# A change to a kernel

A Trainium2 kernel in Tile for eight cores. Each change is traced through the code before it is run; then its result is given, and at the end why.

## The inputs

From the reference program:

~~~python
kernel_name = 'mk_conv_seq_d2_conv_nchw256_7ca1c2'
~~~

The reference program's inputs, by name, type and shape, before any split over the cores:

~~~text
x: bfloat16 [4, 256, 64, 64]
L0_conv_w1: bfloat16 [16, 256]
L0_conv_b1: bfloat16 [16]
L1_conv_weights: bfloat16 [256, 256, 3, 3]
L1_conv_gamma: bfloat16 [256]
L1_conv_beta: bfloat16 [256]
~~~

## The kernel

This version passes the check below.

~~~python
import numpy as np
import ml_dtypes
from concourse import mybir
import concourse.bass as bass
from concourse.libnrt import PhysicalAddress, get_dma_mask_from_physical, logical_to_physical_core_id
BF = mybir.dt.bfloat16
F16 = mybir.dt.float16
F32 = mybir.dt.float32
I32 = mybir.dt.int32
A = mybir.ActivationFunctionType
OP = mybir.AluOpType
AX = mybir.AxisListType
ET = mybir.EngineType
G = [list(range(8))]
NB = 256
XW = 264
SH = 1024.0
RMAX = 240.0
JO = [0, 7, 1, 2, 3, 4, 5, 6]
def input_shard_spec():
    return {"x": (("core_a", "core_b"), None, None, None),
            "L1_conv_weights": (("core_a", "core_b", "hbm"), None, None, None)}
def _consts_16():
    c = np.zeros((128, 518), np.float32)
    for r in range(4):
        c[32 * r + 16, 516] = SH
        for k in range(16):
            c[k, 32 * r + k] = 1.0
            c[k, 128 + 32 * r + 16] = -1.0 / SH
            c[32 * r + k, 256 + 32 * r + 16] = -1.0 / SH
            c[k, 384 + 32 * r + k] = 1.0
            c[32 * r + k, 512 + r] = 1.0
            c[32 * r + k, 517] = 1.0
    return c.astype(np.float16)
def _consts_f():
    selneg = np.zeros((128, 128), np.float32)
    keepc = np.ones((128, 1), np.float32)
    for r in range(4):
        selneg[:, 32 * r + 16] = -1.0 / SH
        keepc[32 * r + 16] = 0.0
    own = np.zeros((128, 4), np.float32)
    for r in range(4):
        own[32 * r:32 * r + 16, r] = 1.0
    return np.concatenate([np.eye(128, dtype=np.float32), selneg, keepc, own], axis=1)
def _masks():
    m = np.zeros((8, 128, 2), np.float32)
    for p in range(8):
        m[p, :, 0] = p % 2
        m[p, :, 1] = 1 - p % 2
    return m
def kernel(tc, ins, outs):
    nc = tc.nc
    x, w1, b1 = ins["x"], ins["L0_conv_w1"], ins["L0_conv_b1"]
    wts, gam, bet = ins["L1_conv_weights"], ins["L1_conv_gamma"], ins["L1_conv_beta"]
    out = outs[0]
    cid = nc.inline_tensor(np.eye(128, dtype=np.float32).astype(ml_dtypes.bfloat16), name="cid")
    csel = nc.inline_tensor(_consts_16(), name="csel")
    cstf = nc.inline_tensor(_consts_f(), name="cstf")
    msk = nc.inline_tensor(_masks(), name="msk")
    pid = nc.partition_id()
    h = pid % 2
    with tc.sbuf_pool(name="main", bufs=1) as P:
        ATc = tc.sbuf_pool(name="att", bufs=1)
        AT = ATc.__enter__()
        Qc = tc.sbuf_pool(name="rot", bufs=2)
        Q = Qc.__enter__()
        w1t = AT.tile([16, 256], BF, name="w1t")
        b1t = AT.tile([16, 1], BF, name="b1t")
        identb = AT.tile([128, 128], BF, name="identb")
        cs16 = AT.tile([128, 518], F16, name="cs16")
        cf = AT.tile([128, 261], F32, name="cf")
        g4 = P.tile([128, 2, 4], BF, name="g4")
        mk = P.tile([128, 2], F32, name="mk")
        xb = AT.tile([128, 2, 4096], BF, name="xb")
        wb = AT.tile([32, 2304], BF, name="wb")
        nc.scalar.dma_start(out=identb[:], in_=cid[:, :])
        nc.scalar.dma_start(out=w1t[:], in_=w1[:, :])
        nc.scalar.dma_start(out=cs16[:], in_=csel[:, :])
        nc.scalar.dma_start(out=b1t[:], in_=b1[:].rearrange("(k o) -> k o", o=1))
        xf = x[0].rearrange("(a p) h w -> p a (h w)", p=128)
        def load_x(lo, n):
            off = (h * 2048 + lo) if lo < 2048 else (2048 - h * 2048 + (lo - 2048))
            nc.sync.dma_start(out=xb[:, :, lo:lo + n], in_=xf[:, :, bass.ds(off, n)])
        load_x(0, 512)
        load_x(512, 512)
        load_x(1024, 1024)
        load_x(2048, 1024)
        load_x(3072, 1024)
        nc.sync.dma_start(out=cf[:], in_=cstf[:, :])
        nc.sync.dma_start(out=wb[:], in_=wts.rearrange("o i a b -> o (i a b)"))
        ident = identb[:]
        repq, selj, seld, rep16 = cs16[:, 0:128], cs16[:, 128:256], cs16[:, 256:384], cs16[0:16, 384:512]
        blk, bcol, frow = cs16[:, 512:516], cs16[:, 516:517], cs16[:, 517:518]
        identf, selneg, keep = cf[:, 0:128], cf[:, 128:256], cf[:, 256:257]
        FQ = AT.tile([128, 512], F16, name="FQ")
        b1h = AT.tile([16, 1], F16, name="b1h")
        FS = AT.tile([128, 2, 512], F16, name="FS")
        FM = AT.tile([128, 2048], F16, name="FM")
        sq = AT.tile([128, 2, 512], BF, name="sq")
        xT = AT.tile([128, 32, XW], BF, name="xT")
        ws = AT.tile([128, 6, 3, 32], BF, name="ws")
        wu = AT.tile([128, 6, 32], BF, name="wu")
        Uo = AT.tile([128, 6, 4, 32], BF, name="Uo")
        Ur = AT.tile([128, 8, 24, 32], BF, name="Ur")
        U = P.tile([128, 6, 4, 256], BF, name="U")
        V = P.tile([128, 4, 2, 34, 32], BF, name="V")
        w1z = AT.tile([128, 2, 32], BF, name="w1z")
        bS = AT.tile([128, 1], F32, name="bS")
        rmx = AT.tile([128, 1], F32, name="rmx")
        rall = AT.tile([1, 1], F32, name="rall")
        apad = P.tile([128, 2, 34, 66], BF, name="apad")
        warm = AT.tile([128, 512], BF, name="warm")
        epst = P.tile([128, 1], F32, name="epst")
        tw = P.tile([128, 1], F32, name="tw")
        MS = tc.manual_schedule(engines={ET.PE, ET.Activation, ET.DVE})
        MS.__enter__()
        nc.vector.memset(warm[:], 0.0)
        nc.vector.memset(w1z[:], 0.0)
        nc.gpsimd.memset(FM[:, 512:2048], 0.0)
        nc.gpsimd.memset(xT[:, :, 256:257], 10.0)
        for c in range(2):
            nc.gpsimd.memset(apad[:, c, :, 0:1], 0.0)
            nc.gpsimd.memset(apad[:, c, :, 65:66], 0.0)
        nc.gpsimd.memset(epst[:], 1e-5)
        Sc = tc.psum_pool(name="psm", bufs=1)
        S = Sc.__enter__()
        with tc.psum_pool(name="ps0", bufs=1) as S0:
            nc.scalar.activation(tw[:], warm[:, 0:1], A.Exp)
            pf = [S.tile([128, 512], F32, name=f"pf{g}", tag=f"acc{g}") for g in range(2)]
            for i in range(7):
                pd = S0.tile([128, 512], F32, name="pd", tag="px", bufs=3)
                nc.tensor.matmul(pd[:], lhsT=warm[:, 0:128], rhs=warm[:], start=True, stop=True)
            pw = S0.tile([128, 512], F32, name="pw", tag="px", bufs=3)
            pwv = pw[:].bitcast(BF)[:, 0:32].rearrange("p (c k) -> p c k", c=2)
            for c in range(2):
                nc.tensor.transpose(pwv[:, c, :], w1t[:, c * 128:(c + 1) * 128], identb[0:16, 0:16])
            nc.vector.tensor_copy(w1z[:, :, 0:16], pwv)
            nc.vector.tensor_copy(b1h[:], b1t[:])
            def fmat(g):
                for c in range(2):
                    for r in range(4):
                        q = 4 * g + r
                        nc.tensor.matmul(pf[g][32 * r:32 * r + 32, :], lhsT=w1z[:, c, :], rhs=xb[:, c, q * 512:(q + 1) * 512],
                                         start=(c == 0), stop=(c == 1), tile_position=(0, 32 * r))
                nc.scalar.activation(FS[:, g, :], pf[g][:], A.Identity, bias=bS[:])
                nc.vector.tensor_tensor(sq[:, g, :], FS[:, g, :], FS[:, g, :], op=OP.mult)
            pxs = {}
            def evac(q):
                nc.vector.tensor_copy(xT[:, 4 * q:4 * q + 4, 0:256], pxs[q])
            def xtr(q, act):
                px = S0.tile([128, 512], F32, name="px", tag="px", bufs=3) if q < 4 else S.tile([128, 512], F32, name="pt", tag="pt", bufs=2)
                pxv = px[:].bitcast(BF).rearrange("p (i c) -> p i c", c=256)
                for i in range(4):
                    for c in range(2):
                        o = q * 512 + i * 128
                        nc.tensor.transpose(pxv[:, i, c * 128:(c + 1) * 128], xb[:, c, o:o + 128], ident)
                pxs[q] = pxv
                if q > 5:
                    return
                if act:
                    nc.scalar.copy(xT[:, 4 * q:4 * q + 4, 0:256], pxv)
                else:
                    nc.vector.tensor_copy(xT[:, 4 * q:4 * q + 4, 0:256], pxv)
            def late_loads():
                for t in range(2):
                    for k, src in enumerate((gam, bet)):
                        nc.sync.dma_start(out=g4[64 * t:64 * t + 64, k, :], in_=src[:].rearrange("(q p) -> p q", p=64), allow_slow_non_contiguous=True)
                nc.sync.dma_start(out=mk[:], in_=msk[bass.ds(pid, 1)].rearrange("a p f -> (a p) f"))
            xtr(0, True)
            pb = S0.tile([128, 512], F32, name="pb", tag="px", bufs=3)
            nc.tensor.matmul(pb[:, 0:1], lhsT=rep16, rhs=b1h[:], start=True, stop=True)
            nc.vector.tensor_tensor(bS[:], pb[:, 0:1], bcol, op=OP.add)
            xtr(1, False)
            fmat(0)
            xtr(2, True)
            xtr(3, False)
            pm = S0.tile([128, 512], F32, name="pm", tag="pm")
            nc.tensor.matmul(pm[:], lhsT=repq, rhs=FS[:, 0, :], start=True, stop=False)
            nc.tensor.matmul(pm[:], lhsT=selj, rhs=sq[:, 0, :], start=False, stop=True)
            nc.scalar.copy(FM[:, 0:512], pm[:])
            pq = S.tile([128, 512], F32, name="pt", tag="pt", bufs=2)
            nc.tensor.matmul(pq[:], lhsT=seld, rhs=sq[:, 0, :], start=True, stop=True)
            nc.vector.scalar_tensor_tensor(FQ[:], FS[:, 0, :], frow, pq[:], op0=OP.mult, op1=OP.add)
            for q in (3, 1, 2):
                for r in range(4):
                    nc.sync.dma_start(out=FM[32 * r:32 * r + 17, q * 512:(q + 1) * 512], in_=FQ[32 * q:32 * q + 17, :])
            late_loads()
            xtr(4, True)
            fmat(1)
            xtr(5, False)
            rp = S.tile([128, 512], F32, name="rp", tag="acc0")
            def rmm(g):
                for i in range(4):
                    nc.tensor.matmul(rp[:, (4 * g + i) * 4:(4 * g + i + 1) * 4], lhsT=sq[:, g, i * 128:(i + 1) * 128], rhs=blk, start=True, stop=True)
            rmm(0)
        x1 = P.tile([128, 2, 2048], BF, name="x1")
        x1g = P.tile([128, 4, 2, 512], BF, name="x1g")
        x1b = P.tile([128, 4, 2, 512], F32, name="x1b")
        xsy = P.tile([128, 4], F32, name="xsy")
        st = P.tile([128, 4, 8], F32, name="st")
        bnd = P.tile([128, 2, 64], BF, name="bnd")
        hal = P.tile([128, 8, 128], BF, name="hal")
        al = P.tile([32, 1], F32, name="al")
        alg = P.tile([32, 8, 1], F32, name="alg")
        al4 = P.tile([128, 4], F32, name="al4")
        na2 = P.tile([128, 4], F32, name="na2")
        ag = P.tile([128, 4], F32, name="ag")
        bt = P.tile([128, 4], F32, name="bt")
        NG = 32
        if True:
            SEc = tc.psum_pool(name="pse", bufs=1)
            SE = SEc.__enter__()
            accs = {}
            dls = {}
            def energy_mm(g, e, p):
                j, gg = JO[g // 4], g % 4
                for s in range(2):
                    for r in range(4):
                        nc.tensor.matmul(e[:, r, s * 256:(s + 1) * 256], lhsT=FS[32 * r:32 * r + 17, s, gg * 128:(gg + 1) * 128],
                                         rhs=FM[32 * r:32 * r + 17, j * NB:(j + 1) * NB], start=True, stop=True, tile_position=(32 * r, 0))
                nc.scalar.activation(p[:], e[:], A.Exp)
            def energy(g):
                e = SE.tile([128, 4, 512], F32, name="e", tag="e")
                p = Q.tile([128, 4, 512], BF, name="p", tag="p")
                energy_mm(g, e, p)
                last["e"] = e
                return p
            last = {}
            def av(g, p, t):
                ji, gg = g // 4, g % 4
                if gg == 0 and t == 0:
                    accs[ji] = [S.tile([128, 512], F32, name=f"acc{u}", tag=f"acc{u}") for u in range(2)]
                    dls[ji] = Q.tile([128, 2, 256], BF, name="dl", tag="dl")
                n = 0
                for s in range(2):
                    for r in range(4):
                        nc.tensor.matmul(accs[ji][t][:, 0:257], lhsT=p[:, r, s * 256 + t * 128:s * 256 + (t + 1) * 128],
                                         rhs=xT[:, s * 16 + 4 * r + gg, 0:257], start=(gg == 0 and n == 0), stop=(gg == 3 and n == 7))
                        n += 1
                if gg == 3:
                    rr = Q.tile([128, 1], F32, name="rr", tag="rr")
                    nc.vector.reciprocal(rr[:], accs[ji][t][:, 256:257])
                    nc.vector.tensor_scalar(dls[ji][:, t, :], accs[ji][t][:, 0:256], rr[:], None, op0=OP.mult)
            def winograd_in(rows, eng):
                ev0, od0 = apad[:, :, rows, 0:64:2], apad[:, :, rows, 1:65:2]
                ev1, od1 = apad[:, :, rows, 2:66:2], apad[:, :, rows, 3:66:2]
                eng.tensor_tensor(V[:, 0, :, rows, :], ev0, ev1, op=OP.subtract)
                eng.tensor_tensor(V[:, 1, :, rows, :], od0, ev1, op=OP.add)
                eng.tensor_tensor(V[:, 2, :, rows, :], ev1, od0, op=OP.subtract)
                eng.tensor_tensor(V[:, 3, :, rows, :], od0, od1, op=OP.subtract)
            def post(ji):
                j = JO[ji]
                pt = S.tile([128, 512], F32, name="pt", tag="pt", bufs=2)
                pv = pt[:].bitcast(BF)[:, 0:512].rearrange("p (c n) -> p c n", c=2)
                for t in range(2):
                    for c in range(2):
                        nc.tensor.transpose(pv[:, c, t * 128:(t + 1) * 128], dls[ji][:, t, c * 128:(c + 1) * 128], ident)
                xs = x1[:, :, j * NB:(j + 1) * NB]
                nc.vector.tensor_tensor(xs, pv, xb[:, :, j * NB:(j + 1) * NB], op=OP.add)
                for c in range(2):
                    nc.scalar.activation(apad[:, c, 1 + 4 * j:5 + 4 * j, 1:65], x1[:, c, j * NB:(j + 1) * NB].rearrange("p (a b) -> p a b", b=64), A.Sign)
                winograd_in(slice(1 + 4 * j, 5 + 4 * j), nc.vector)
                t, o = (j // 2) % 2, (j % 2) * 256
                for hh in range(2):
                    nc.sync.dma_start(out=x1g[64 * t:64 * t + 64, hh:4:2, j // 4, o:o + 256], in_=x1[64 * hh:64 * hh + 64, :, j * NB:(j + 1) * NB])
                if ji == 1:
                    nc.gpsimd.tensor_copy(bnd[:], apad[:, :, bass.ds(32 - 31 * h, 1), 1:65].rearrange("p c a f -> p c (a f)"))
                    with tc.collective(replica_groups=G, shared_outs=[hal[:]], sems=32) as cc:
                        inc = cc.remote_dma_broadcast_einops(hal[:], bnd[:].rearrange("p a b -> p (a b)"), remote_sem=cc.sems[0], repeat="R p f -> S p R f")
                        cc.wait_inc(cc.sems[0], inc, acquire=[hal[:]])
                    hv = hal[:, bass.ds((pid // 2) * 2 + 1 - h, 1), :].rearrange("p a (c f) -> p (a c) f", c=2)
                    nc.gpsimd.tensor_scalar(apad[:, :, 0, 1:65], hv, mk[:, 0:1], None, op0=OP.mult)
                    nc.gpsimd.tensor_scalar(apad[:, :, 33, 1:65], hv, mk[:, 1:2], None, op0=OP.mult)
                    winograd_in(slice(0, 1), nc.gpsimd)
                    winograd_in(slice(33, 34), nc.gpsimd)
            def wown():
                pt = S.tile([128, 512], F32, name="pt", tag="acc1")
                pv = pt[:].bitcast(BF)[:, 0:576].rearrange("p (k o) -> p k o", o=32)
                for k in range(18):
                    src = wb[:, (k // 9) * 1152:(k // 9 + 1) * 1152].rearrange("p (c t) -> p c t", t=9)[:, :, k % 9]
                    nc.tensor.transpose(pv[:, k, :], src, identb[0:32, 0:32])
                nc.scalar.activation(ws[:].rearrange("p a t o -> p (a t) o"), pv, A.Sign)
            if True:
                prev = energy(0)
                xtr(6, False)
                rmm(1)
                nc.vector.tensor_reduce(rmx[:], rp[:, 0:32], axis=AX.X, op=OP.max)
                evac(6)
                nc.tensor.transpose(rp[0:1, 128:256], rmx[:], identf)
                nc.vector.tensor_reduce(rall[:], rp[0:1, 128:256], axis=AX.X, op=OP.max)
                xtr(7, False)
                evac(7)
                wown()
                rv = nc.values_load(rall[0:1, 0:1].bitcast(I32), skip_runtime_bounds_check_because="compare only")
                with tc.If(rv > int(np.float32(RMAX).view(np.int32)), preferred_fallthrough_block=False):
                    e0 = last["e"]
                    with tc.For_i(0, 16) as t:
                        mx = Q.tile([128, 8], F32, name="mx")
                        fz = Q.tile([128, 4, 128], F16, name="fz")
                        cols = bass.ds(t * 128, 128)
                        for b in range(8):
                            g, r = b // 4, b % 4
                            if g == 0:
                                nc.vector.tensor_scalar(fz[:, r, :], FM[:, cols], cf[:, 257 + r:258 + r], None, op0=OP.mult)
                            nc.tensor.matmul(e0[:, r, :], lhsT=fz[:, r, :], rhs=FS[:, g, :], start=True, stop=True)
                            nc.vector.tensor_reduce(mx[:, b:b + 1], e0[:, r, :], axis=AX.X, op=OP.max)
                        m1 = Q.tile([128, 1], F32, name="m1")
                        nc.vector.tensor_reduce(m1[:], mx[:], axis=AX.X, op=OP.max)
                        mr = Q.tile([128, 128], F32, name="mr")
                        nc.vector.tensor_scalar(mr[:], selneg, m1[:], None, op0=OP.mult)
                        nc.tensor.matmul(e0[:, 0, 0:128], lhsT=mr[:], rhs=identf, start=True, stop=True)
                        nc.vector.scalar_tensor_tensor(FM[:, cols], FM[:, cols], keep, e0[:, 0, 0:128], op0=OP.mult, op1=OP.add)
                    energy_mm(0, e0, prev)
                def alpha():
                    nc.vector.tensor_reduce(al[:], wb[:], axis=AX.X, op=OP.add, apply_absolute_value=True)
                    with tc.collective(replica_groups=G, shared_outs=[alg[:]], sems=2, stream="alpha") as cc:
                        inc = cc.remote_dma_broadcast_einops(alg[:], al[:], remote_sem=cc.sems[0], repeat="R p f -> S p R f")
                        cc.wait_inc(cc.sems[0], inc, acquire=[alg[:]])
                    for t in range(2):
                        for hh in range(2):
                            nc.sync.dma_start(out=al4[64 * t + 32 * hh:64 * t + 32 * hh + 32, :], in_=alg[:, hh:8:2, 0], allow_slow_non_contiguous=True)
                def alpha2():
                    nc.vector.tensor_scalar(al4[:], al4[:], 0.5 / 2304.0, None, op0=OP.mult)
                    nc.vector.tensor_tensor(ag[:], al4[:], g4[:, 0, :], op=OP.mult)
                    nc.vector.tensor_tensor(na2[:], al4[:], al4[:], op=OP.mult)
                    nc.vector.tensor_copy(bt[:], g4[:, 1, :])
                def winograd_w():
                    nc.gpsimd.tensor_tensor(wu[:], ws[:, :, 0, :], ws[:, :, 2, :], op=OP.add)
                    nc.gpsimd.tensor_tensor(Uo[:, :, 1, :], wu[:], ws[:, :, 1, :], op=OP.add)
                    nc.gpsimd.tensor_tensor(Uo[:, :, 2, :], wu[:], ws[:, :, 1, :], op=OP.subtract)
                    nc.gpsimd.tensor_tensor(Uo[:, :, 0, :], ws[:, :, 0, :], ws[:, :, 0, :], op=OP.add)
                    nc.gpsimd.tensor_tensor(Uo[:, :, 3, :], ws[:, :, 2, :], ws[:, :, 2, :], op=OP.add)
                    with tc.collective(replica_groups=G, shared_outs=[Ur[:]], sems=2, stream="wts") as cc:
                        inc = cc.remote_dma_broadcast_einops(Ur[:].rearrange("p r a o -> p r (a o)"), Uo[:].rearrange("p a j o -> p (a j o)"), remote_sem=cc.sems[0], repeat="R p f -> S p R f")
                        cc.wait_inc(cc.sems[0], inc, acquire=[Ur[:]])
                    Uv = U[:].rearrange("p a j (r o) -> p r (a j) o", r=8)
                    for r in range(8):
                        nc.gpsimd.tensor_copy(Uv[:, r], Ur[:, r])
                for g in range(1, NG + 1):
                    nxt = energy(g) if g < NG else None
                    if g == NG - 1:
                        nc.scalar.activation(tw[:], epst[:], A.Sqrt)
                    av(g - 1, prev, 0)
                    if (g - 1) % 4 == 0 and g > 1:
                        post((g - 1) // 4 - 1)
                    if g == 2:
                        alpha()
                    if g == 14:
                        alpha2()
                    if g == 29:
                        for q in range(4):
                            nc.gpsimd.tensor_scalar(x1b[:, q, 0, :], x1g[:, q, 0, :], bt[:, q:q + 1], None, op0=OP.add)
                    if g == 31:
                        nc.vector.tensor_copy(xsy[:], x1b[:, :, 0, 0])
                    if g == 1:
                        winograd_w()
                    av(g - 1, prev, 1)
                    prev = nxt
                SEc.__exit__(None, None, None)
                SBc = tc.psum_pool(name="psb", bufs=1)
                SB = SBc.__enter__()
                zt = P.tile([128, 4, 2, 512], F16, name="zt")
                junk = P.tile([128, 256], BF, name="junk")
                cur = {}
                def banks(s):
                    if s == 0:
                        return [SB.tile([128, 512], F32, name="m", tag=f"m{i}")[:, 0:256] for i in range(4)]
                    return [S.tile([128, 512], F32, name="m", tag=t, bufs=b)[:, 0:256] for t, b in (("acc0", 1), ("acc1", 1), ("pt", 2), ("pt", 2))]
                def comp(q, s, i):
                    if i == 0:
                        cur["m"] = banks(s)
                        cur["cc"] = P.tile([128, 2, 256], F16, name="cc", tag="cc", bufs=2)
                        cur["ab"] = P.tile([128, 2, 256], F16, name="ab", tag="ab", bufs=2)
                    mt, cc_, ab = cur["m"], cur["cc"], cur["ab"]
                    zv = zt[:, q, s, :].rearrange("p (n e) -> p e n", e=2)
                    n, j = 0, (1, 2, 0, 3)[i]
                    for c in range(2):
                        for dy in range(3):
                            for t in range(2):
                                r0 = 16 * s + 8 * t + dy
                                nc.tensor.matmul(mt[i][64 * t:64 * t + 64, :], lhsT=U[:, 3 * c + dy, j, q * 64:(q + 1) * 64],
                                                 rhs=V[:, j, c, r0:r0 + 8, :].rearrange("p a b -> p (a b)"), start=(n == 0), stop=(n == 5), tile_position=(0, 64 * t))
                            n += 1
                    if i < 2:
                        nc.scalar.copy(cc_[:, i, :], mt[i])
                    if i == 1:
                        nc.vector.tensor_tensor(ab[:, 0, :], cc_[:, 0, :], cc_[:, 1, :], op=OP.add)
                        nc.vector.tensor_tensor(ab[:, 1, :], cc_[:, 0, :], cc_[:, 1, :], op=OP.subtract)
                    if i >= 2:
                        e = i - 2
                        k = 2 * s + e
                        nc.vector.scalar_tensor_tensor(zv[:, e], ab[:, e, :], 1.0, mt[i], op0=OP.mult, op1=OP.add if e == 0 else OP.subtract,
                                                       accum_out=st[:, q, k:k + 1])
                        if k == 3:
                            nc.vector.scalar_tensor_tensor(junk[:], zv[:, e], 1.0 / 16384.0, zv[:, e], op0=OP.mult, op1=OP.mult, accum_out=st[:, q, 4 + k:5 + k])
                        else:
                            nc.scalar.activation(junk2[:], zv[:, e], A.Square, scale=1.0 / 128.0, accum_out=st[:, q, 4 + k:5 + k])
                    if (s, i) == (1, 1):
                        nc.scalar.activation(x1b[:, q, 1, :], x1g[:, q, 1, :], A.Identity, bias=bt[:, q:q + 1])
                fo = P.tile([128, 4, 2, 512], BF, name="fo")
                junk2 = P.tile([128, 256], BF, name="junk2")
                comp(0, 0, 0)
                post(7)
        Qc.__exit__(None, None, None)
        ATc.__exit__(None, None, None)
        with tc.sbuf_pool(name="tail", bufs=1) as TL:
            gat = TL.tile([128, 4, 7, 2, 512], BF, name="gat")
            ov = out[:].rearrange("b (q p) (e s t y) w -> q t p s b e (y w)", q=4, e=2, s=2, t=2)
            def conv(q, steps):
                for s in range(2):
                    for i in range(4):
                        if (q, s, i) != (0, 0, 0):
                            comp(q, s, i)
                        if steps and (s, i) in steps:
                            steps[(s, i)]()
                sg = P.tile([128, 2, 8, 8], F32, name=f"sg{q}")
                with tc.collective(replica_groups=G, shared_outs=[sg[:]], sems=1, stream=f"st{q}") as cc:
                    inc = cc.remote_dma_broadcast_einops(sg[:, 0], st[:, q, :], remote_sem=cc.sems[0], repeat="R p f -> S p R f")
                    for t in range(2):
                        inc += cc.remote_dma_broadcast_einops(sg[64 * t:64 * t + 64, 1], st[64 - 64 * t:128 - 64 * t, q, :], remote_sem=cc.sems[0], repeat="R p f -> S p R f")
                    cc.wait_inc(cc.sems[0], inc, acquire=[sg[:]])
                return finish_steps(q, sg)
            def finish_steps(q, sg):
                sm = P.tile([128, 2], F32, name=f"sm{q}")
                nm = P.tile([128, 1], F32, name=f"nm{q}")
                u = P.tile([128, 1], F32, name=f"u{q}")
                w = P.tile([128, 1], F32, name=f"w{q}")
                def fin(s):
                    nc.vector.scalar_tensor_tensor(fo[:, q, s, :], zt[:, q, s, :], u[:], x1b[:, q, s, :], op0=OP.mult, op1=OP.add)
                def norm():
                    nc.vector.tensor_reduce(sm[:], sg[:].rearrange("p a r (k e) -> p k (a r) e", k=2), axis=AX.XY, op=OP.add)
                    nc.vector.tensor_scalar(w[:], sm[:, 0:1], sm[:, 0:1], -1.0 / 16384.0 ** 2, op0=OP.mult, op1=OP.mult)
                    nc.vector.tensor_scalar(w[:], w[:], sm[:, 1:2], 0.0, op0=OP.add, op1=OP.max)
                    nc.scalar.activation(u[:], w[:], A.Sqrt, scale=na2[:, q:q + 1], bias=epst[:])
                    nc.vector.tensor_scalar(nm[:], sm[:, 0:1], -1.0 / 16384.0, None, op0=OP.mult)
                def affine():
                    zq = zt[:, q].rearrange("p s f -> p (s f)")
                    nc.vector.tensor_scalar(zq, zq, nm[:], None, op0=OP.add)
                    nc.vector.reciprocal(u[:], u[:])
                    nc.vector.tensor_tensor(u[:], u[:], ag[:, q:q + 1], op=OP.mult)
                    fin(0)
                    fin(1)
                    send(q)
                return {(0, 1): norm, (0, 3): affine}
            sends = []
            def send(q):
                with tc.collective(replica_groups=G, shared_outs=[gat[:, q]], sems=5, stream=f"send{q}") as cc:
                    sends.append(cc)
                    for arm in tc.SwitchCoreId([ET.Pool, ET.SP], n=256):
                        r = arm.logical % 8
                        dst = logical_to_physical_core_id(arm.logical - r, arm.node_id_4, trn_type="TRN2")
                        pa = PhysicalAddress.from_phys(dst, node_id=arm.node_id_4)
                        if r != 0:
                            mask = get_dma_mask_from_physical(arm.pa.phys, dst)
                            n = bin(mask).count("1")
                            for k in range(4):
                                s, ps = k // 2, slice(64 * (k % 2), 64 * (k % 2) + 64)
                                cc.remote_dma(gat[ps, q, r - 1, s], fo[ps, q, s], remote_sem=cc.sems[k], pid=pa.pnc, routing_id=pa.rid, dma_engine_mask=mask, local_sem=cc.sems[4])
                            for k in ((), (0,), (1,), (2, 3))[q]:
                                sends[k].wait_inc(sends[k].sems[4], 4 * n, acquire_for_writing=[fo[:, k]], block_collective=True)
                            continue
                        tot = sum(bin(get_dma_mask_from_physical(logical_to_physical_core_id(arm.logical + k, arm.node_id_4, trn_type="TRN2"), dst)).count("1") for k in range(1, 8))
                        for s in range(2) if q in (0, 3) else (slice(0, 2),):
                            for t in range(2):
                                nc.sync.dma_start(out=ov[q, t, :, s, 0, 0], in_=fo[64 * t:64 * t + 64, q, s])
                        cc.wait_entry_barrier(synchronizes=[gat[:, q]])
                        for k in range(4):
                            s, t = k // 2, k % 2
                            ps = slice(64 * t, 64 * t + 64)
                            cc.wait_inc(cc.sems[k], tot, acquire=[gat[ps, q, :, s]])
                            nc.sync.dma_start(out=ov[q, t, :, s, :, 1], in_=gat[ps, q, 0:7:2, s])
                            nc.sync.dma_start(out=ov[q, t, :, s, 1:4, 0], in_=gat[ps, q, 1:7:2, s])
            steps = None
            for q in range(4):
                steps = conv(q, steps)
            for k in ((0, 1), (0, 3)):
                steps[k]()
        SBc.__exit__(None, None, None)
        Sc.__exit__(None, None, None)
        MS.__exit__(None, None, None)
~~~

## The check

Each version is built for the chip and then run in the instruction-level simulator with its race detector on. The run must end, and the outputs must be finite and agree with the reference within bounds. A version can fail by a data race, a semaphore race, a deadlock, NaN or inf, wrong values, a read of memory that it has not written, or a refusal by the build. The simulator fills memory that was never written with NaN and refuses most reads of bytes that still belong to an earlier tile. Tile gives a tile its slot at its first write; tiles of one tag take their slots in the order in which the code first writes them, while other ready work may be reordered; a deadlock over slots is found when the kernel is built.

## Change 1, to the kernel above

~~~diff
--- before.py
+++ after.py
@@ -16,6 +16,7 @@
 XW = 264
 SH = 1024.0
 RMAX = 240.0
+PERM = (1, 2, 3, 4, 0, 5)
 JO = [0, 7, 1, 2, 3, 4, 5, 6]
 def input_shard_spec():
     return {"x": (("core_a", "core_b"), None, None, None),
@@ -99,11 +100,11 @@
         sq = AT.tile([128, 2, 512], BF, name="sq")
         xT = AT.tile([128, 32, XW], BF, name="xT")
         ws = AT.tile([128, 6, 3, 32], BF, name="ws")
-        wu = AT.tile([128, 6, 32], BF, name="wu")
-        Uo = AT.tile([128, 6, 4, 32], BF, name="Uo")
-        Ur = AT.tile([128, 8, 24, 32], BF, name="Ur")
-        U = P.tile([128, 6, 4, 256], BF, name="U")
-        V = P.tile([128, 4, 2, 34, 32], BF, name="V")
+        wu = AT.tile([128, 3, 6, 32], BF, name="wu")
+        Uo = AT.tile([128, 6, 6, 32], BF, name="Uo")
+        Ur = AT.tile([128, 8, 36, 32], BF, name="Ur")
+        U = P.tile([128, 6, 6, 256], BF, name="U")
+        V = P.tile([128, 6, 2, 42, 16], BF, name="V")
         w1z = AT.tile([128, 2, 32], BF, name="w1z")
         bS = AT.tile([128, 1], F32, name="bS")
         rmx = AT.tile([128, 1], F32, name="rmx")
@@ -195,7 +196,6 @@
             rmm(0)
         x1 = P.tile([128, 2, 2048], BF, name="x1")
         x1g = P.tile([128, 4, 2, 512], BF, name="x1g")
-        x1b = P.tile([128, 4, 2, 512], F32, name="x1b")
         xsy = P.tile([128, 4], F32, name="xsy")
         st = P.tile([128, 4, 8], F32, name="st")
         bnd = P.tile([128, 2, 64], BF, name="bnd")
@@ -241,13 +241,27 @@
                     rr = Q.tile([128, 1], F32, name="rr", tag="rr")
                     nc.vector.reciprocal(rr[:], accs[ji][t][:, 256:257])
                     nc.vector.tensor_scalar(dls[ji][:, t, :], accs[ji][t][:, 0:256], rr[:], None, op0=OP.mult)
-            def winograd_in(rows, eng):
-                ev0, od0 = apad[:, :, rows, 0:64:2], apad[:, :, rows, 1:65:2]
-                ev1, od1 = apad[:, :, rows, 2:66:2], apad[:, :, rows, 3:66:2]
-                eng.tensor_tensor(V[:, 0, :, rows, :], ev0, ev1, op=OP.subtract)
-                eng.tensor_tensor(V[:, 1, :, rows, :], od0, ev1, op=OP.add)
-                eng.tensor_tensor(V[:, 2, :, rows, :], ev1, od0, op=OP.subtract)
-                eng.tensor_tensor(V[:, 3, :, rows, :], od0, od1, op=OP.subtract)
+            def winograd_in(rows, eng, nr):
+                d = [apad[:, :, rows, k:k + 61:4] for k in range(6)]
+                tm = [Q.tile([128, 2, nr, 16], BF, name="wt", tag=f"wt{k}_{nr}") for k in range(6)]
+                v = [V[:, k, :, rows, :] for k in range(6)]
+                def sub(o, a, b):
+                    eng.tensor_tensor(o, a, b, op=OP.subtract)
+                def mac(o, a, k, b):
+                    eng.scalar_tensor_tensor(o, a, k, b, op0=OP.mult, op1=OP.add)
+                p, q, r, s, u, w = [x_[:] for x_ in tm]
+                mac(p, d[2], -4.0, d[4])
+                mac(q, d[1], -4.0, d[3])
+                eng.tensor_tensor(v[1], p, q, op=OP.add)
+                sub(v[2], p, q)
+                sub(r, d[4], d[2])
+                sub(s, d[3], d[1])
+                mac(v[3], s, 2.0, r)
+                mac(v[4], s, -2.0, r)
+                sub(u, d[0], d[2])
+                mac(v[0], u, 4.0, r)
+                sub(w, d[5], d[3])
+                mac(v[5], s, -4.0, w)
             def post(ji):
                 j = JO[ji]
                 pt = S.tile([128, 512], F32, name="pt", tag="pt", bufs=2)
@@ -259,7 +273,7 @@
                 nc.vector.tensor_tensor(xs, pv, xb[:, :, j * NB:(j + 1) * NB], op=OP.add)
                 for c in range(2):
                     nc.scalar.activation(apad[:, c, 1 + 4 * j:5 + 4 * j, 1:65], x1[:, c, j * NB:(j + 1) * NB].rearrange("p (a b) -> p a b", b=64), A.Sign)
-                winograd_in(slice(1 + 4 * j, 5 + 4 * j), nc.vector)
+                winograd_in(slice(1 + 4 * j, 5 + 4 * j), nc.vector, 4)
                 t, o = (j // 2) % 2, (j % 2) * 256
                 for hh in range(2):
                     nc.sync.dma_start(out=x1g[64 * t:64 * t + 64, hh:4:2, j // 4, o:o + 256], in_=x1[64 * hh:64 * hh + 64, :, j * NB:(j + 1) * NB])
@@ -271,8 +285,7 @@
                     hv = hal[:, bass.ds((pid // 2) * 2 + 1 - h, 1), :].rearrange("p a (c f) -> p (a c) f", c=2)
                     nc.gpsimd.tensor_scalar(apad[:, :, 0, 1:65], hv, mk[:, 0:1], None, op0=OP.mult)
                     nc.gpsimd.tensor_scalar(apad[:, :, 33, 1:65], hv, mk[:, 1:2], None, op0=OP.mult)
-                    winograd_in(slice(0, 1), nc.gpsimd)
-                    winograd_in(slice(33, 34), nc.gpsimd)
+                    winograd_in(slice(0, 34, 33), nc.gpsimd, 2)
             def wown():
                 pt = S.tile([128, 512], F32, name="pt", tag="acc1")
                 pv = pt[:].bitcast(BF)[:, 0:576].rearrange("p (k o) -> p k o", o=32)
@@ -320,16 +333,23 @@
                         for hh in range(2):
                             nc.sync.dma_start(out=al4[64 * t + 32 * hh:64 * t + 32 * hh + 32, :], in_=alg[:, hh:8:2, 0], allow_slow_non_contiguous=True)
                 def alpha2():
-                    nc.vector.tensor_scalar(al4[:], al4[:], 0.5 / 2304.0, None, op0=OP.mult)
+                    nc.vector.tensor_scalar(al4[:], al4[:], 1.0 / 2304.0, None, op0=OP.mult)
                     nc.vector.tensor_tensor(ag[:], al4[:], g4[:, 0, :], op=OP.mult)
                     nc.vector.tensor_tensor(na2[:], al4[:], al4[:], op=OP.mult)
                     nc.vector.tensor_copy(bt[:], g4[:, 1, :])
                 def winograd_w():
-                    nc.gpsimd.tensor_tensor(wu[:], ws[:, :, 0, :], ws[:, :, 2, :], op=OP.add)
-                    nc.gpsimd.tensor_tensor(Uo[:, :, 1, :], wu[:], ws[:, :, 1, :], op=OP.add)
-                    nc.gpsimd.tensor_tensor(Uo[:, :, 2, :], wu[:], ws[:, :, 1, :], op=OP.subtract)
-                    nc.gpsimd.tensor_tensor(Uo[:, :, 0, :], ws[:, :, 0, :], ws[:, :, 0, :], op=OP.add)
-                    nc.gpsimd.tensor_tensor(Uo[:, :, 3, :], ws[:, :, 2, :], ws[:, :, 2, :], op=OP.add)
+                    g0, g1, g2 = (ws[:, :, k, :] for k in range(3))
+                    gp = nc.gpsimd
+                    gp.tensor_tensor(wu[:, 0], g0, g2, op=OP.add)
+                    gp.tensor_tensor(Uo[:, :, 1, :], wu[:, 0], g1, op=OP.add)
+                    gp.tensor_tensor(Uo[:, :, 2, :], wu[:, 0], g1, op=OP.subtract)
+                    gp.tensor_scalar(wu[:, 1], g2, 4.0, None, op0=OP.mult)
+                    gp.tensor_tensor(wu[:, 1], wu[:, 1], g0, op=OP.add)
+                    gp.tensor_tensor(wu[:, 2], g1, g1, op=OP.add)
+                    gp.tensor_tensor(Uo[:, :, 3, :], wu[:, 1], wu[:, 2], op=OP.add)
+                    gp.tensor_tensor(Uo[:, :, 4, :], wu[:, 1], wu[:, 2], op=OP.subtract)
+                    gp.tensor_copy(Uo[:, :, 0, :], g0)
+                    gp.tensor_copy(Uo[:, :, 5, :], g2)
                     with tc.collective(replica_groups=G, shared_outs=[Ur[:]], sems=2, stream="wts") as cc:
                         inc = cc.remote_dma_broadcast_einops(Ur[:].rearrange("p r a o -> p r (a o)"), Uo[:].rearrange("p a j o -> p (a j o)"), remote_sem=cc.sems[0], repeat="R p f -> S p R f")
                         cc.wait_inc(cc.sems[0], inc, acquire=[Ur[:]])
@@ -347,11 +367,8 @@
                         alpha()
                     if g == 14:
                         alpha2()
-                    if g == 29:
-                        for q in range(4):
-                            nc.gpsimd.tensor_scalar(x1b[:, q, 0, :], x1g[:, q, 0, :], bt[:, q:q + 1], None, op0=OP.add)
                     if g == 31:
-                        nc.vector.tensor_copy(xsy[:], x1b[:, :, 0, 0])
+                        nc.vector.tensor_copy(xsy[:], x1g[:, :, 0, 0])
                     if g == 1:
                         winograd_w()
                     av(g - 1, prev, 1)
@@ -361,58 +378,97 @@
                 SB = SBc.__enter__()
                 zt = P.tile([128, 4, 2, 512], F16, name="zt")
                 junk = P.tile([128, 256], BF, name="junk")
-                cur = {}
-                def banks(s):
-                    if s == 0:
-                        return [SB.tile([128, 512], F32, name="m", tag=f"m{i}")[:, 0:256] for i in range(4)]
-                    return [S.tile([128, 512], F32, name="m", tag=t, bufs=b)[:, 0:256] for t, b in (("acc0", 1), ("acc1", 1), ("pt", 2), ("pt", 2))]
-                def comp(q, s, i):
-                    if i == 0:
-                        cur["m"] = banks(s)
-                        cur["cc"] = P.tile([128, 2, 256], F16, name="cc", tag="cc", bufs=2)
-                        cur["ab"] = P.tile([128, 2, 256], F16, name="ab", tag="ab", bufs=2)
-                    mt, cc_, ab = cur["m"], cur["cc"], cur["ab"]
-                    zv = zt[:, q, s, :].rearrange("p (n e) -> p e n", e=2)
-                    n, j = 0, (1, 2, 0, 3)[i]
+                cur = {"n": 0}
+                def bank():
+                    tg = ("m0", "m1", "m2", "m3", "pt", "acc0", "pt", "acc1")[cur["n"] % 8]
+                    cur["n"] += 1
+                    if tg[0] == "m":
+                        return SB.tile([128, 512], F32, name="m", tag=tg)[:, 0:256]
+                    return S.tile([128, 512], F32, name="m", tag=tg, bufs=2 if tg == "pt" else 1)[:, 0:256]
+                def mm(q, i, s=None):
+                    j = PERM[i]
+                    if not s:
+                        cur[q, i] = bank()
+                    mt = cur[q, i].rearrange("p (s f) -> p s f", s=2)
+                    n = 0
                     for c in range(2):
                         for dy in range(3):
                             for t in range(2):
-                                r0 = 16 * s + 8 * t + dy
-                                nc.tensor.matmul(mt[i][64 * t:64 * t + 64, :], lhsT=U[:, 3 * c + dy, j, q * 64:(q + 1) * 64],
-                                                 rhs=V[:, j, c, r0:r0 + 8, :].rearrange("p a b -> p (a b)"), start=(n == 0), stop=(n == 5), tile_position=(0, 64 * t))
+                                r0 = 8 * t + dy
+                                rhs = V[:, j, c, r0:r0 + 32, :].rearrange("p (s y) a -> p s (y a)", s=2)[:, :, 0:128]
+                                o = mt[64 * t:64 * t + 64]
+                                if s is not None:
+                                    rhs, o = rhs[:, s], o[:, s]
+                                nc.tensor.matmul(o, lhsT=U[:, 3 * c + dy, j, q * 64:(q + 1) * 64], rhs=rhs, start=(n == 0), stop=(n == 5), tile_position=(0, 64 * t))
                             n += 1
-                    if i < 2:
-                        nc.scalar.copy(cc_[:, i, :], mt[i])
-                    if i == 1:
-                        nc.vector.tensor_tensor(ab[:, 0, :], cc_[:, 0, :], cc_[:, 1, :], op=OP.add)
-                        nc.vector.tensor_tensor(ab[:, 1, :], cc_[:, 0, :], cc_[:, 1, :], op=OP.subtract)
-                    if i >= 2:
-                        e = i - 2
-                        k = 2 * s + e
-                        nc.vector.scalar_tensor_tensor(zv[:, e], ab[:, e, :], 1.0, mt[i], op0=OP.mult, op1=OP.add if e == 0 else OP.subtract,
-                                                       accum_out=st[:, q, k:k + 1])
-                        if k == 3:
-                            nc.vector.scalar_tensor_tensor(junk[:], zv[:, e], 1.0 / 16384.0, zv[:, e], op0=OP.mult, op1=OP.mult, accum_out=st[:, q, 4 + k:5 + k])
-                        else:
-                            nc.scalar.activation(junk2[:], zv[:, e], A.Square, scale=1.0 / 128.0, accum_out=st[:, q, 4 + k:5 + k])
-                    if (s, i) == (1, 1):
-                        nc.scalar.activation(x1b[:, q, 1, :], x1g[:, q, 1, :], A.Identity, bias=bt[:, q:q + 1])
+                def square(q, e, zv, eng):
+                    if eng is nc.vector:
+                        eng.scalar_tensor_tensor(junk[:], zv[:, e], 1.0 / 16384.0, zv[:, e], op0=OP.mult, op1=OP.mult, accum_out=st[:, q, 4 + e:5 + e])
+                    else:
+                        eng.activation(junk2[:], zv[:, e], A.Square, scale=1.0 / 128.0, accum_out=st[:, q, 4 + e:5 + e])
+                def copies(q, i):
+                    if i == 0:
+                        cur["cc"] = P.tile([128, 4, 256], F16, name="cc", tag="cc", bufs=2)
+                        cur["ab"] = P.tile([128, 6, 256], F16, name="ab", tag="ab", bufs=2)
+                    if i < 4:
+                        nc.scalar.activation(cur["cc"][:, i, :], cur[q, i], A.Copy, scale=-1.0 / 6.0 if i < 2 else 1.0 / 24.0)
+                def transf(q, i, part):
+                    cc_, ab = cur["cc"], cur["ab"]
+                    zv = zt[:, q].rearrange("p s (n e) -> p e (s n)", e=4)
+                    V_ = nc.vector
+                    def mac(o, a, k, b, e=None):
+                        V_.scalar_tensor_tensor(o, a, k, b, op0=OP.mult, op1=OP.add, **({} if e is None else {"accum_out": st[:, q, e:e + 1]}))
+                    if i in (1, 3) and part == 0:
+                        V_.tensor_tensor(ab[:, i - 1, :], cc_[:, i - 1, :], cc_[:, i, :], op=OP.add)
+                        V_.tensor_tensor(ab[:, i, :], cc_[:, i - 1, :], cc_[:, i, :], op=OP.subtract)
+                        if i == 3:
+                            mac(zv[:, 2], ab[:, 2, :], 4.0, ab[:, 0, :], 2)
+                            square(q, 2, zv, nc.scalar)
+                    if i == 3 and part == 1:
+                        mac(zv[:, 1], ab[:, 3, :], 2.0, ab[:, 1, :], 1)
+                        square(q, 1, zv, nc.scalar)
+                    if i == 3 and part == 2:
+                        V_.tensor_tensor(ab[:, 4, :], ab[:, 0, :], ab[:, 2, :], op=OP.add)
+                        mac(ab[:, 5, :], ab[:, 3, :], 8.0, ab[:, 1, :])
+                    if i == 4 and part == 0:
+                        mac(zv[:, 0], cur[q, 4], 0.25, ab[:, 4, :], 0)
+                        square(q, 0, zv, nc.scalar)
+                    if i == 5 and part == 0:
+                        mac(zv[:, 3], cur[q, 5], 1.0, ab[:, 5, :], 3)
+                        square(q, 3, zv, nc.vector)
                 fo = P.tile([128, 4, 2, 512], BF, name="fo")
                 junk2 = P.tile([128, 256], BF, name="junk2")
-                comp(0, 0, 0)
+                mm(0, 0, 0)
                 post(7)
         Qc.__exit__(None, None, None)
         ATc.__exit__(None, None, None)
         with tc.sbuf_pool(name="tail", bufs=1) as TL:
             gat = TL.tile([128, 4, 7, 2, 512], BF, name="gat")
             ov = out[:].rearrange("b (q p) (e s t y) w -> q t p s b e (y w)", q=4, e=2, s=2, t=2)
-            def conv(q, steps):
-                for s in range(2):
-                    for i in range(4):
-                        if (q, s, i) != (0, 0, 0):
-                            comp(q, s, i)
-                        if steps and (s, i) in steps:
-                            steps[(s, i)]()
+            def conv(q, st_):
+                if q == 0:
+                    for i in range(1, 6):
+                        mm(0, i, 0)
+                for i in range(6):
+                    mm(q, i, 1 if q == 0 else None)
+                    if q == 1 and i == 3:
+                        st_["norm"]()
+                    copies(q, i)
+                    if q == 1 and i == 3:
+                        st_["scale"]()
+                    for part in range(3):
+                        transf(q, i, part)
+                        if q == 1 and i == 3 and part < 2:
+                            st_["add"](part)
+                            if part == 1:
+                                send(0)
+                    if q > 1 and i == 3:
+                        st_["norm"]()
+                        st_["scale"]()
+                if q > 1:
+                    st_["add"](0)
+                    st_["add"](1)
+                    send(q - 1)
                 sg = P.tile([128, 2, 8, 8], F32, name=f"sg{q}")
                 with tc.collective(replica_groups=G, shared_outs=[sg[:]], sems=1, stream=f"st{q}") as cc:
                     inc = cc.remote_dma_broadcast_einops(sg[:, 0], st[:, q, :], remote_sem=cc.sems[0], repeat="R p f -> S p R f")
@@ -425,23 +481,23 @@
                 nm = P.tile([128, 1], F32, name=f"nm{q}")
                 u = P.tile([128, 1], F32, name=f"u{q}")
                 w = P.tile([128, 1], F32, name=f"w{q}")
-                def fin(s):
-                    nc.vector.scalar_tensor_tensor(fo[:, q, s, :], zt[:, q, s, :], u[:], x1b[:, q, s, :], op0=OP.mult, op1=OP.add)
+                yh = P.tile([128, 2, 512], BF, name="yh", tag="yh", bufs=2)
+                bi = P.tile([128, 1], F32, name=f"bi{q}")
                 def norm():
                     nc.vector.tensor_reduce(sm[:], sg[:].rearrange("p a r (k e) -> p k (a r) e", k=2), axis=AX.XY, op=OP.add)
                     nc.vector.tensor_scalar(w[:], sm[:, 0:1], sm[:, 0:1], -1.0 / 16384.0 ** 2, op0=OP.mult, op1=OP.mult)
                     nc.vector.tensor_scalar(w[:], w[:], sm[:, 1:2], 0.0, op0=OP.add, op1=OP.max)
                     nc.scalar.activation(u[:], w[:], A.Sqrt, scale=na2[:, q:q + 1], bias=epst[:])
                     nc.vector.tensor_scalar(nm[:], sm[:, 0:1], -1.0 / 16384.0, None, op0=OP.mult)
-                def affine():
-                    zq = zt[:, q].rearrange("p s f -> p (s f)")
-                    nc.vector.tensor_scalar(zq, zq, nm[:], None, op0=OP.add)
+                def scale():
                     nc.vector.reciprocal(u[:], u[:])
                     nc.vector.tensor_tensor(u[:], u[:], ag[:, q:q + 1], op=OP.mult)
-                    fin(0)
-                    fin(1)
-                    send(q)
-                return {(0, 1): norm, (0, 3): affine}
+                    nc.vector.scalar_tensor_tensor(bi[:], nm[:], u[:], bt[:, q:q + 1], op0=OP.mult, op1=OP.add)
+                    for s in range(2):
+                        nc.scalar.activation(yh[:, s, :], zt[:, q, s, :], A.Identity, scale=u[:], bias=bi[:])
+                def add(s):
+                    nc.vector.tensor_tensor(fo[:, q, s, :], yh[:, s, :], x1g[:, q, s, :], op=OP.add)
+                return {"norm": norm, "scale": scale, "add": add}
             sends = []
             def send(q):
                 with tc.collective(replica_groups=G, shared_outs=[gat[:, q]], sems=5, stream=f"send{q}") as cc:
@@ -473,8 +529,11 @@
             steps = None
             for q in range(4):
                 steps = conv(q, steps)
-            for k in ((0, 1), (0, 3)):
-                steps[k]()
+            steps["norm"]()
+            steps["scale"]()
+            steps["add"](0)
+            steps["add"](1)
+            send(3)
         SBc.__exit__(None, None, None)
         Sc.__exit__(None, None, None)
         MS.__exit__(None, None, None)
~~~

### Trace

1. The diff, in order:
- `PERM` is new.
- `Uo`, `Ur`, `U` and `V` take six Winograd components, and `wu` becomes [128, 3, 6, 32]. `V` is [128, 6, 2, 42, 16].
- `x1b` goes.
- `winograd_in` is rewritten with scratch tags `wt{k}_{nr}` in `Q`. The halo call becomes one call over `slice(0, 34, 33)`.
- `alpha2` scales by 1/2304 instead of 0.5/2304.
- `winograd_w` builds six filters.
- `xsy` now reads `x1g`.
- `banks`/`comp` become `bank`, `mm`, `copies`, `transf` and `square`, with `cc` [128,4,256] and `ab` [128,6,256].
- `conv` is reordered. `affine`/`fin` become `scale`/`add` through `yh` and `bi`, and `send` moves.

2. Do the column slices fit? `k:k+61:4` gives 0,4,..,60 for k=0 and 5,9,..,65 for k=5, sixteen each in width 66. Columns 0 and 65 come from the memsets and 1..64 from Sign or the halo writes. `slice(0, 34, 33)` picks rows 0 and 33 in both the 34-row `apad` and the 42-row `V`. The scratch is [128,2,nr,16], with nr 4 and 2, and shapes match.

3. Is the input transform right?
- v1 = -4d1-4d2+d3+d4 and v2 = 4d1-4d2-d3+d4.
- With r=d4-d2 and s=d3-d1, v3 = r+2s and v4 = r-2s.
- v0 = 4(d0-d2)+r = 4d0-5d2+d4. v5 = -4s+d5-d3 = 4d1-5d3+d5.

These are the F(4,3) rows. Entries are small integers of magnitude at most 10, exact in bf16.

4. Is the filter side right? Components 1 and 2 are g0±g1+g2, and the copies scale them by -1/6. Components 3 and 4 are g0±2g1+4g2, scaled by 1/24. Component 0 is g0, scaled by 0.25 in `mac(zv[:, 0], ...)`, and component 5 is g2 with scale 1. `PERM` = (1,2,3,4,0,5) puts i=4 on component 0 and i=5 on component 5, as `transf` expects. `wu[:, 0]` is [128,6,32], like `ws[:, :, 0, :]`. `Uo` flattens to 6·6·32 = 1152 and an `Ur` row is 36·32 = 1152. `Uv` gives (a j) = 36. All agree.

5. Output transform: ab0=m1+m2, ab1=m1-m2, ab2=m3+m4, ab3=m3-m4.
- y0 = m0/4+ab0+ab2 and y1 = ab1+2ab3.
- y2 = ab0+4ab2 and y3 = ab1+8ab3+m5.

Correct, and undoubled, so `1.0 / 2304.0` fits. The old form doubled the result and used 0.5. Each `ab` column is written by part 0 (0..3) or part 2 (4, 5) before its reader. fp16 values are of order tens to hundreds, so the rounding is around a thousandth of the output's spread, even with the factor 8.

6. Does a matmul read `V` rows that nobody wrote? Rows 34..41 are never written. For t=1, dy=2, r0=10: the slice is 10:42, split into s=2 blocks of 16 rows, and `[:, :, 0:128]` keeps 8 rows. s=0 reads 10..17, s=1 reads 26..33. The largest row is 33. Every kept row is written.

7. Is the early `mm(0, 0, 0)` too early? It needs rows 0..17. Row 17 belongs to j=4, which is ji=5, posted at g=25. Rows 25..28 (j=6) come with `post(7)`, and the s=1 matmuls that need them follow in the code.

8. Accumulation bits: `mm(0, i, 1)` starts with `start=True` in a bank whose s=0 half is done. By the Trainium skill's PSUM page, first_mm clears bits over the bank and written quadrants, not data, so a finished half stays. For q>0 one group covers both halves. t=0 and t=1 lie in separate quadrants.

9. Bank slots:
- q=0 takes m0,m1,m2,m3,pt,acc0.
- q=1 takes pt,acc1,m0,m1,m2,m3.
- q=2 takes pt,acc0,pt,acc1,m0,m1.

Four SB banks and four S banks make eight. At q=1, i=2 wants m0, whose reader `copies(0, 0)` stands earlier. At q=2 pt replaces the tile of (0,4), read by `mac(zv[:, 0], ...)` in conv(0). `if not s` reuses the tile only for s=1. No slot cycle appears.

10. Layout of `zt`: PSUM column s·128+y·16+a carries output e at s·512+4(16y+a)+e = s·512+64y+4a+e, as `"p s (n e) -> p e (s n)"` gives. Each statistic column is written once per q: 0..3 sums, 4..7 squares. `sg`'s `(k e)` with e=4 still matches.

11. Normalisation: bi = -mean·u+bt and yh = u·z+bi, then `fo` = yh+x1g. The same affine map. `x1g` has 512 columns per s, filled by all eight posts, the last by `post(7)`; Tile waits for those DMAs. `xsy` at g=31 reads columns of j=0 and j=2, posted before then.

12. Cross-core order: `send(q-1)` stands before the `st{q}` collective, as before. A root blocked in `send(q-1)` waits for peers whose sends need `st{q-1}`, which every core sends ahead of its own `send(q-1)`. `sends[k]` is filled in order 0,1,2,3. No cycle.

13. Space, attention phase: P about 96 KB, AT about 74 KB, Q about 18 KB, total near 188 KB under 208. In the tail P plus `gat` at 57,344 B is less.

14. Operand legality: `eng.scalar_tensor_tensor` now runs on gpsimd, SBUF only, so the PSUM ban does not bite. Its apad operand has three free dims (2, rows, 16 at step 4) that do not merge. The ISA layout on the SBUF page has four step/count pairs, but the Trainium skill does not say the limit of this instruction, nor whether Pool takes it. This question stays open. The `transf` PSUM reads take one PSUM tensor each, on VectorE, and outputs go to SBUF.

15. Weighing: algebra, indices, banks and order all close. The riskiest new access is the 32-row window of `V`, closed by `[:, :, 0:128]`, which stops at row 33. The remaining risk is a build refusal of the Pool form. The forecast is a pass.

Verdict before the run: it passes the check (chance of passing: 75 in 100).

### Result

The version was refused by the build.

~~~text
AssertionError: scalar_tensor_tensor: in0 lowers to [[4488, 128], [2244, 2], [66, 4], [4, 16]], which has 3 free dimensions of more than one element; the compiler back end takes at most two besides the partition dimension (contiguous dimensions merge: slice or rearrange the operand so that they do, or issue one scalar_tensor_tensor per outer index) (the compiler back end: "ScalarTensorTensor instruction requires 2D or 3D inputs")
~~~

## Trying a fix

Step 14 found this fault but looked only at the gpsimd call. In the message, `[66, 4]` is four rows, so the refused operand is an `in0` of `mac` from `post`'s `nc.vector` call; `[2244, 2]` is its channel pair. Splitting `mac` by that pair mends both engines and the halo outputs.

~~~diff
--- before.py
+++ after.py
@@ -249,5 +249,6 @@
                     eng.tensor_tensor(o, a, b, op=OP.subtract)
                 def mac(o, a, k, b):
-                    eng.scalar_tensor_tensor(o, a, k, b, op0=OP.mult, op1=OP.add)
+                    for c in range(2):
+                        eng.scalar_tensor_tensor(o[:, c], a[:, c], k, b[:, c], op0=OP.mult, op1=OP.add)
                 p, q, r, s, u, w = [x_[:] for x_ in tm]
                 mac(p, d[2], -4.0, d[4])
~~~

Each operand of `mac` in `winograd_in` now has at most two free dimensions: rows at 66 (2178 for the halo) and sixteen columns at 4. The `V` and scratch slices are no wider, and the `zv` operands in `transf` merge to one dimension. Values, order and space are unchanged. The risk left is that the build refuses `scalar_tensor_tensor` on gpsimd, which this refusal may have hidden; numerical bounds are a smaller one. Chance of passing: 66 in 100.

The patched version was refused by the build.

~~~text
ValueError: I-803: Engine Pool is invalid for TensorScalarPtr instruction. Must be DVE. A scalar_tensor_tensor runs only on the Vector engine (DVE), and the compiler refuses the program. Use nc.vector.scalar_tensor_tensor
~~~

### A second try, on top of the first

The run shows the first fault gone and a second one, which it hid: the dimension refusal no longer appears, and now the engine is refused. The change's `mac` calls `eng.scalar_tensor_tensor`, and `winograd_in(slice(0, 34, 33), nc.gpsimd, 2)` passes Pool as `eng`; the message allows this instruction on DVE only. The line in `mac` set it off, since the old transform used only `tensor_tensor`. The repair has to supply `a * k + b` on Pool in permitted instructions: `tensor_scalar` into scratch, then `tensor_tensor`, both already used on Pool. Moving the halo call to `nc.vector` would make the in-order vector queue wait for the halo broadcast during attention. The other `scalar_tensor_tensor` calls printed are all on `nc.vector`, and `winograd_w` uses none.

~~~diff
--- before.py
+++ after.py
@@ -250,5 +250,10 @@
                 def mac(o, a, k, b):
                     for c in range(2):
-                        eng.scalar_tensor_tensor(o[:, c], a[:, c], k, b[:, c], op0=OP.mult, op1=OP.add)
+                        if nr == 4:
+                            eng.scalar_tensor_tensor(o[:, c], a[:, c], k, b[:, c], op0=OP.mult, op1=OP.add)
+                        else:
+                            z = Q.tile([128, nr, 16], BF, name="wz", tag="wz")
+                            eng.tensor_scalar(z[:], a[:, c], k, None, op0=OP.mult)
+                            eng.tensor_tensor(o[:, c], z[:], b[:, c], op=OP.add)
                 p, q, r, s, u, w = [x_[:] for x_ in tm]
                 mac(p, d[2], -4.0, d[4])
~~~

Only the halo call has `nr` 2, so Pool now meets only `tensor_scalar` and `tensor_tensor`, with at most two free dimensions in `mac`. The products are integers of magnitude at most 8, exact in bf16. The tag `wz` holds 64 bytes per slot, two slots, and each tile is read straight after its write, so no slot cycle arises. A refusal or a tolerance miss further on in the rewritten tail, hidden until now, is the main risk. Chance of passing: 73 in 100.

The patched version passed the check.

The run confirms both refusals gone and the outputs within bounds, though on no chip. The patch cures the fault and keeps the change. It gives up the fused Pool form and one call per `mac`. "mends both engines" was false: the split mended operand form, while Pool still could not run the instruction. `if nr == 4` stands in for an engine test, so a four-row call on gpsimd would be refused again. No run tested the final Pool branch unsplit.

## Why change 1 failed

Two rules of the build decide the case, and both come from its messages. A `scalar_tensor_tensor` operand may have at most two free dimensions of more than one element after contiguous ones merge, and the instruction runs on the Vector engine alone. Before the change neither rule applied to `winograd_in`: it used only `tensor_tensor`, on Vector and on Pool, and its three-dimensional `apad` slices passed in that form.

On a chip. The build refuses this version, so no program exists and nothing reaches a chip.

On a chip. The build refuses this version, so no program exists and nothing reaches a chip.

The trace in hindsight. Step 14 reached the spot and left it. It wrote that the operand "has three free dims (2, rows, 16 at step 4) that do not merge" and doubted "whether Pool takes it", then "This question stays open". Both doubts were right. Step 15 kept only the Pool form as the remaining risk and still forecast a pass. The dimension doubt was tied to gpsimd, although `winograd_in(slice(1 + 4 * j, 5 + 4 * j), nc.vector, 4)` issues the same form on Vector for every block.

Step 2 checked that the slices fit, that their columns are written and that the "shapes match". It never asked whether each opcode accepts the pattern. Step 15 named the 32-row window of `V` as the riskiest new access, and the patched version passes with that window as it was.

The printed code offered a warning. Each `scalar_tensor_tensor` in the passing kernel is on `nc.vector`, with operands that reduce to at most two free dimensions. The old three-dimensional `apad` reads and the halo's input transform on Pool went through `tensor_tensor`. That contrast proves no limit, but it showed that the earlier build vouched for neither the pattern nor the engine.

To carry over. When a change gives strided slices to `scalar_tensor_tensor`, write out each operand's step and count pairs, merge what is contiguous, and check that at most two free dimensions remain. Then check each engine that the helper is called with: this instruction runs only on Vector, so on Pool `a * k + b` has to be built from other instructions, such as `tensor_scalar` and then `tensor_tensor`.
